# A change to a kernel

A Trainium2 kernel in raw Bass. Each change is traced through the code before it is run; then its result is given, and at the end why.

## The inputs

From the reference program:

~~~python
kernel_name = 'mk_sandwich_d1_jaxref_r8_f89b91'
~~~

The reference program's inputs, by name, type and shape:

~~~text
L0_attn_x: float32 [16, 512, 128]
L0_attn_Wq: float32 [128, 128]
L0_attn_Wk: float32 [128, 128]
L0_attn_Wv: float32 [128, 128]
L0_attn_Wo: float32 [128, 128]
L0_ffn_wqkv: float32 [2, 128, 1536]
L0_ffn_q_scale: float32 [2, 64]
L0_ffn_k_scale: float32 [2, 64]
L0_ffn_wo: float32 [2, 512, 128]
L0_ffn_ln_g: float32 [2, 128]
L0_ffn_ln_b: float32 [2, 128]
L0_ffn_w1: float32 [2, 128, 682]
L0_ffn_b1: float32 [2, 682]
L0_ffn_w2: float32 [2, 341, 128]
L0_ffn_b2: float32 [2, 128]
~~~

## The kernel

This version passes the check below. Parts that the changes do not touch are left out, as marked.

~~~python
from contextlib import ExitStack
import numpy as np
import concourse.bass as bass
from concourse import mybir
B, T, D = 16, 512, 128
P = 128
NT = T // P
STREAMS = 2
ROUNDS = B // STREAMS
LA_HEADS, LA_DH = 16, 8
GROUPS, SLOTS = 4, 4
DEPTH, HEADS, DH, WIN = 2, 8, 64, 64
INNER = HEADS * DH
# ... lines 14 to 20 left out
VW = DH + 1
# ... lines 22 to 28 left out
def _constants():
# ... lines 30 to 54 left out
    q, k = np.arange(WIN)[:, None], np.arange(WIN)[None, :]
    own, before = np.where(k <= q, 0, MASKED), np.where(k >= q, 0, MASKED)
    later = np.concatenate([np.concatenate([own, before], 1), np.concatenate([before, own], 1)], 0)
    first = later.copy()
    first[:WIN, WIN:] = MASKED
    put("mask_first", np.tile(first, (1, 4)))
    put("mask_later", np.tile(later, (1, 4)))
    idx = np.arange(0, DH, 2, dtype=f)
    inv = (f(1.0) / f(10000.0) ** (idx / f(DH))).astype(f)
    t = np.arange(T, dtype=f)
    ang = (t[:, None] * inv[None, :]).astype(f)
    base = ((idx + f(0.4 * DH)) / f(1.4 * DH)).astype(f)
    scale = (base[None, :] ** ((t - T // 2) / f(WIN // 2))[:, None]).astype(f)
    c, s = np.cos(ang), np.sin(ang)
    put("q_cos", rows(np.concatenate([c * scale, c * scale], 1)))
    put("q_sin", rows(np.concatenate([-s * scale, s * scale], 1)))
    put("k_cos", rows(np.concatenate([c / scale, c / scale], 1)))
    put("k_sin", rows(np.concatenate([-s / scale, s / scale], 1)))
    return np.concatenate(parts, 1)
CONSTANTS = _constants()
NCONST = CONST_COLS["mask_first"][0]
NSETUP = CONSTANTS.shape[1] - NCONST
class Step:
    def __init__(self, kind, s, l=0, j=0, n=0):
        self.kind, self.s, self.l, self.j, self.n = kind, s, l, j, n
    def moved(self, by):
        return Step(self.kind, self.s, self.l, self.j, self.n + by)
SPAN = {"qkv_tile": 4.2, "yt": 0.53, "awo": 1.5, "h": 1.5, "sh": 4, "h2t": 1.5, "w1": 7.2, "w2": 3.5, "ln_in": 1.18,
        "norm_in": 2, "ln_attn": 1.5, "norm_attn": 1.5, "ln_mid": 2.55, "norm_mid": 1.4, "ln_ffn": 3,
        "norm_ffn": 1.4, "ln_out": 4.2, "norm_out": 1.4}
LAG = {"phi": 0.85, "at": 1.67, "as": 2.79, "ao": 3.3, "qkt": 1.7, "pt": 1.56, "o": 2.34, "ot": 3.09, "wo": 4.27}
ROUND = 282
PHASES = [{"before": (9.0, 16.9), "linear": (20.7, 54.4), "after": (27.2, 62.6), "qkv0": (62.7, 89.9),
           "attn0": (87.2, 142.4), "ffn0": (142.4, 187.9), "qkv1": (182.8, 229.0), "attn1": (224.7, 262.0),
           "ffn1": (266.2, 281.3)},
          {"before": (93.5, 98.8), "linear": (98.8, 148.9), "after": (145.4, 146.3), "qkv0": (148, 176.9),
           "attn0": (176.8, 214.1), "ffn0": (214.1, 229), "qkv1": (229, 281.8), "attn1": (269.5, 327.7),
           "ffn1": (335.9, 363.9)}]
# ... lines 93 to 98 stand in the diff
def one_by_one(s, l, kinds):
    out, at = [], 0.0
    for kind in kinds:
        out.append((at, Step(kind, s, l)))
        at += SPAN[kind]
    return out, at
def pipelined(s, l, kinds, count):
    out = [(j + LAG.get(kind, 0), Step(kind, s, l, j)) for kind in kinds for j in range(count)]
    return out, count + LAG.get(kinds[-1], 0)
def phase(s, name):
    if name == "before":
        return one_by_one(s, 0, ("ln_in", "norm_in", "yt"))
    if name == "linear":
        return pipelined(s, 0, ("aqkv", "phi", "at", "as", "ao"), NT)
    if name == "after":
        return one_by_one(s, 0, ("awo", "ln_attn", "norm_attn", "ln_mid", "norm_mid"))
    l = int(name[-1])
    if name.startswith("qkv"):
        before, t0 = one_by_one(s, l, ("h",))
        tiles, t1 = pipelined(s, l, ("qkv", "qkt"), NT)
        per_tile = SPAN["qkv_tile"]
        return before + [(t0 + t * per_tile, x) for t, x in tiles], t0 + (t1 + 0.5) * per_tile
    if name.startswith("attn"):
        out, _ = pipelined(s, l, ("s", "pt", "o"), UNITS)
        for kind in ("ot", "wo"):
            out += [(2 * j + 1 + LAG[kind], Step(kind, s, l, j)) for j in range(NT)]
        return out, UNITS + LAG["wo"]
    kinds = ("sh", "ln_ffn", "norm_ffn", "h2t", "w1", "w2") + (("ln_out", "norm_out") if l == DEPTH - 1 else ())
    return one_by_one(s, l, kinds)
def window(engine):
    placed = []
    for s in range(STREAMS):
        at = latest = -1.0
        for name, (start, end) in PHASES[s].items():
            steps, whole = phase(s, name)
            if name.startswith("attn"):
                at = latest = -1.0
            for t, step in sorted(steps, key=lambda x: (x[0], -x[1].j)):
# ... lines 137 to 145 left out
def banks_of(steps, count):
    free, banks = [0.0] * BANKS, {}
    for turn in range(2):
        for time, step in steps:
# ... lines 150 to 156 left out
LN_ORDER = {"ln_in": 0, "ln_attn": 1, "ln_mid": 2, "ln_ffn": 3, "ln_out": 5}
LN_ORDER.update({k.replace("ln_", "norm_"): n for k, n in LN_ORDER.items()})
def order_of(step):
    if step.kind in LN_ORDER:
        return LN_ORDER[step.kind] + (step.l if step.kind.endswith("_ffn") else 0)
    return step.l * tiles_of(step.kind) + step.j
def tiles_of(kind):
    if kind in ("s", "pt", "o"):
        return UNITS
    if kind in ("qkv", "qkt", "ot", "wo", "aqkv", "phi", "at", "as", "ao"):
        return NT
    return 1
def steps_of(kind):
    if kind in LN_ORDER:
        return 6
    return tiles_of(kind) * (DEPTH if kind in ("h", "qkv", "qkt", "s", "pt", "o", "ot", "wo", "sh", "h2t", "w1", "w2") else 1)
class Signal:
    def __init__(self, nc, ctx, name, kind, incs=1, per_inc=1, steps=None):
        self.steps = steps_of(kind) if steps is None else steps
        self.incs, self.per_inc = incs, per_inc
        self.sems = [ctx.enter_context(nc.semaphore(f"{name}_{s}")) for s in range(STREAMS)]
    def start(self):
        return self.steps * self.incs * self.per_inc
    def of(self, step):
        return self.sems[step.s]
    def at(self, i, step, k=None, back=0, order=None):
        k = self.incs if k is None else k
        order = order_of(step) if order is None else order
        fixed = (((step.n + 1) * self.steps + order - back) * self.incs + k) * self.per_inc
        return self.sems[step.s], i.times(self.start()) + fixed
class Round:
    def __init__(self, eng, i):
        self.eng, self.i, self.kept = eng, i, {}
    def times(self, by):
        if isinstance(self.i, int):
            return self.i * by
        if by not in self.kept:
            self.kept[by] = self.eng.snap(self.i * by)
        return self.kept[by]
def build(nc, x, wq, wk, wv, wo_la, wqkv, q_scale, k_scale, wo, ln_g, ln_b, w1, b1, w2, b2, consts, out):
# ... lines 197 to 200 left out
    with ctx:
# ... lines 202 to 213 left out
        wqkv_sb = sb("wqkv_sb", [P, DEPTH, 2, 3 * INNER], f16)
        wo_sb = sb("wo_sb", [P, DEPTH, PAIRS, D])
        w1_sb = sb("w1_sb", [P, DEPTH, 2, 2 * HID], f16)
        w2_sb = sb("w2_sb", [P, DEPTH, 3, D])
        b2_rows = sb("b2_rows", [P, DEPTH, D])
        b1_cols = sb("b1_cols", [P, DEPTH, 2, 3])
        ln_cols = sb("ln_cols", [P, DEPTH, 2])
        rope = sb("rope", [P, DEPTH, 4, NT * DH])
# ... lines 222 to 226 left out
        v_rows = [sb(f"v_rows{s}", [P, NT, HEADS, VW]) for s in range(STREAMS)]
        v_even = [sb(f"v_even{s}", [P, NT, HEADS, VW]) for s in range(STREAMS)]
# ... lines 229 to 257 left out
        o_rows = sb("o_rows", [P, INNER])
        o_cols = sb("o_cols", [P, INNER])
        h2_rows = sb("h2_rows", [P, NT, D])
        h2_whole = h2_rows[:, :, :].rearrange("p j d -> p (j d)")
        h2_cols = sb("h2_cols", [P, 2, T], f16)
        hidden = sb("hidden", [P, 3, T])
        def k_windows(of, ahead, first):
            ap = of[..., first:first + WIN]
            return bass.AP(tensor=ap.tensor, offset=ap.offset, ap=[*ap.ap[:-1], [ODD + ahead, 2], list(ap.ap[-1])])
        def turned_keys(copy, st, b, half):
            rows = slice(half * DH, (half + 1) * DH)
            return copy(k_windows(k_cols[st.s][rows, :, half, :], WIN, st.j * WIN),
                        bank[b[0]][rows, :].rearrange("p (c e n) -> p c e n", c=PAIRS, e=2))
        bank = [ctx.enter_context(nc.psum_tensor(f"bank{b}", [P, 512], f32)) for b in range(BANKS)]
        def signal(name, kind, incs=1, per_inc=1, steps=None):
            return Signal(nc, ctx, name, kind, incs, per_inc, steps)
        pe_yt = signal("pe_yt", "yt")
        pe_aqkv = signal("pe_aqkv", "aqkv")
        pe_at = signal("pe_at", "at")
        pe_as = signal("pe_as", "as", GROUPS)
        pe_ao = signal("pe_ao", "ao")
        pe_awo = signal("pe_awo", "awo")
        pe_h = signal("pe_h", "h")
        pe_qkv = signal("pe_qkv", "qkv", 3)
        pe_qkt = signal("pe_qkt", "qkt", 2)
        pe_s = signal("pe_s", "s")
        pe_pt = signal("pe_pt", "pt")
        pe_o = signal("pe_o", "o")
        pe_ot = signal("pe_ot", "ot")
        pe_wo = signal("pe_wo", "wo")
        pe_sh = signal("pe_sh", "sh")
        pe_h2t = signal("pe_h2t", "h2t")
        pe_w1 = signal("pe_w1", "w1", 6)
        pe_w2 = signal("pe_w2", "w2")
        act_yt = signal("act_yt", "yt")
        act_av = signal("act_av", "aqkv")
        act_slots = signal("act_slots", "as")
# ... lines 295 to 301 stand in the diff
        act_pt = signal("act_pt", "pt")
        act_ot = signal("act_ot", "ot")
        act_h2x = signal("act_h2x", "sh")
        act_h2t = signal("act_h2t", "h2t", 2)
        act_gelu = signal("act_gelu", "w1", 3)
        dve_ln = signal("dve_ln", "ln_in", 4 + 4 + 1 + 4)
        dve_arope = signal("dve_arope", "aqkv", 2)
        dve_aphi = signal("dve_aphi", "aqkv", 2)
        dve_sm = signal("dve_sm", "as", GROUPS)
        dve_ao = signal("dve_ao", "ao", 3)
        dve_state = signal("dve_state", "ao", 2, steps=NT - 1)
        dve_xmid = signal("dve_xmid", "ln_attn", steps=1)
        dve_rope = signal("dve_rope", "qkv", 4)
        dve_k_rotated = signal("dve_k_rotated", "qkv")
        dve_ss = signal("dve_ss", "qkv", 2)
        dve_k = signal("dve_k", "qkt")
        dve_max = signal("dve_max", "s", 2)
        dve_on = signal("dve_on", "o", 2)
        dve_h = signal("dve_h", "h", 2)
        dve_h2t = signal("dve_h2t", "h2t")
        dve_wo = signal("dve_wo", "wo")
        dve_h2 = signal("dve_h2", "sh")
        dve_u = signal("dve_u", "w1", 3)
        dve_w2 = signal("dve_w2", "w2")
        dve_out = signal("dve_out", "ln_out", steps=1)
        pool_rstd = signal("pool_rstd", "ln_in")
        pool_qexp = signal("pool_qexp", "at")
        pool_ar = signal("pool_ar", "aqkv")
# ... lines 330 to 342 stand in the diff
            "w2": [(dve_w2, 1)],
        }
        banks_by_name = banks_of(window("tensor"), {kind: len(of) for kind, of in RELEASED.items()})
        def plan(steps, users):
            taken, users = [], dict(users)
            for step in steps:
                mine = []
                for b, readers in zip(banks_by_name[name_of(step)], RELEASED.get(step.kind, [])):
                    mine.append((b, users.get(b, [])))
                    last = Step("norm_attn", step.s, n=step.n) if step.kind == "awo" else step
                    users[b] = [(sig, k, last) for sig, k in zip(readers[::2], readers[1::2])]
                taken.append(mine)
            return taken, users
        def one_round_on(users):
            return {b: [(sig, k, st.moved(-1)) for sig, k, st in u] for b, u in users.items()}
        def rounds_of(engine):
            body = [x for _, x in window(engine)]
            return ([x for x in body if x.n == 0],
                    body,
                    [x for x in body if x.n < 0])
        first_steps, body_steps, last_steps = rounds_of("tensor")
        first_plan, first_users = plan(first_steps, {})
        _, body_users = plan(body_steps, {})
        before = {b: one_round_on(body_users).get(b, []) + one_round_on(first_users).get(b, []) for b in range(BANKS)}
        body_plan, _ = plan(body_steps, before)
        last_plan, _ = plan(last_steps, before)
        def whole_program(eng, engine, run):
            first, body, last = rounds_of(engine)
            run(Round(eng, 0), first)
            with eng.Fori(1, ROUNDS) as i:
                run(Round(eng, i), body)
            run(Round(eng, ROUNDS), last)
        setup_const = room[:, 4 * D:4 * D + NSETUP]
        whole_wqkv = [q_cols[l][:, :, :].rearrange("p c n -> p (c n)")[:, 0:3 * INNER] for l in range(DEPTH)]
        whole_w1 = [room[:, 4 * D + NSETUP + l * 2 * HID:4 * D + NSETUP + (l + 1) * 2 * HID] for l in range(DEPTH)]
        qk_scale = room[:, 4 * D + NSETUP + DEPTH * 2 * HID:4 * D + NSETUP + DEPTH * 2 * (HID + DH)].rearrange(
            "p (l w c) -> p l w c", l=DEPTH, w=2)
# ... lines 380 to 382 left out
        LOADS = 2 + 4 + DEPTH * (1 + 1 + 1 + 1 + 1 + 1 + 6 + 2 + 2)
        with nc.Block() as block:
            @block.sync
            def _(sp):
                sp.dma_start(const[:, :], consts[:, 0:NCONST]).then_inc(loaded, 16)
                sp.dma_start(setup_const, consts[:, NCONST:NCONST + NSETUP]).then_inc(loaded, 16)
                for n, w in enumerate((wq, wk, wv, wo_la)):
                    sp.dma_start(room[:, n * D:(n + 1) * D], w).then_inc(loaded, 16)
                for l in range(DEPTH):
                    sp.dma_start(whole_wqkv[l], wqkv[l]).then_inc(loaded, 16)
                    sp.dma_start(wo_sb[:, l, :, :], wo[l].rearrange("(c p) n -> p c n", p=P)).then_inc(loaded, 16)
                    sp.dma_start(whole_w1[l], w1[l]).then_inc(loaded, 16)
                    sp.dma_start(w2_sb[:, l, 0:2, :], w2[l, 0:256, :].rearrange("(c p) n -> p c n", p=P)).then_inc(loaded, 16)
                    sp.dma_start(w2_sb[0:HID - 256, l, 2, :], w2[l, 256:HID, :]).then_inc(loaded, 16)
                    sp.dma_start(b2_rows[:, l, :], b2[l:l + 1, :].to_broadcast([P, D])).then_inc(loaded, 16)
                    for half in range(2):
                        for c, (at, n) in enumerate(HID_CHUNKS):
                            sp.dma_start(b1_cols[0:n, l, half, c:c + 1],
                                         b1[l, half * HID + at:half * HID + at + n].unsqueeze(1)).then_inc(loaded, 16)
                    sp.dma_start(ln_cols[:, l, 0:1], ln_g[l].unsqueeze(1)).then_inc(loaded, 16)
                    sp.dma_start(ln_cols[:, l, 1:2], ln_b[l].unsqueeze(1)).then_inc(loaded, 16)
                    sp.dma_start(qk_scale[:, l, 0, :], q_scale[l:l + 1, :].to_broadcast([P, DH])).then_inc(loaded, 16)
                    sp.dma_start(qk_scale[:, l, 1, :], k_scale[l:l + 1, :].to_broadcast([P, DH])).then_inc(loaded, 16)
                for sig in every:
                    for sem in sig.sems:
                        sp.sem_inc(sem, sig.start())
            @block.gpsimd
            def _(pool):
                for s in range(STREAMS):
                    pool.memset(k_cols[s][:, :, :, :], 0.0)
                    pool.memset(v_rows[s][:, :, :, :], 1.0)
# ... lines 414 to 423 left out
            def _(act):
                act.wait_ge(loaded, 16 * LOADS)
                for l in range(DEPTH):
# ... lines 427 to 429 left out
            def _(dve):
                dve.wait_ge(loaded, 16 * LOADS)
                for l in range(DEPTH):
                    for c, (_, n) in enumerate(HID_CHUNKS):
                        of = b1_cols[0:n, l, 0, c:c + 1]
                        dve.tensor_scalar(of, of, W_SCALE, None, ALU.mult)
                    for n, (whole, halves) in enumerate(((whole_wqkv[l], wqkv_sb[:, l, :, :]),
                                                         (whole_w1[l], w1_sb[:, l, :, :]))):
                        dve.wait_ge(halved, 2 * l + n + 1)
                        dve.scalar_tensor_tensor(out=halves[:, 1, :], in0=whole, scalar=W_SCALE, in1=halves[:, 0, :],
                                                 op0=ALU.mult, op1=ALU.subtract)
                dve.tensor_copy(ident_h[:, :], ident)
                dve.tensor_copy(mask_h[:, 0, :], cst("mask_first"))
                dve.tensor_copy(mask_h[:, 1, :], cst("mask_later"))
                for l in range(DEPTH):
                    for w, (names, by) in enumerate(((("q_cos", "q_sin"), QK_SCALE), (("k_cos", "k_sin"), 1.0))):
                        sc = qk_scale[:, l, w, :].rearrange("p (a b) -> p a b", a=2)
                        for c, name in enumerate(names):
                            scales = sc[:, ::-1, :] if c else sc
                            for j in range(NT):
                                dve.scalar_tensor_tensor(
                                    out=rope[:, l, 2 * w + c, j * DH:(j + 1) * DH].rearrange("p (a b) -> p a b", a=2),
                                    in0=cst(name)[:, j * DH:(j + 1) * DH].rearrange("p (a b) -> p a b", a=2),
                                    scalar=by, in1=scales, op0=ALU.mult, op1=ALU.mult)
                for s in range(STREAMS):
                    dve.memset(v_even[s][:, 1:NT, :, :], 1.0)
                    dve.memset(v_even[s][0:WIN, 0, :, :], 1.0)
                    dve.memset(v_even[s][WIN:P, 0, :, :], 0.0)
                dve.wait_ge(turned, 1)
                dve.tensor_copy(w_la[:, :], bank[0][:, 0:3 * D])
                dve.tensor_copy(wo_la_t[:, :], bank[0][:, 3 * D:4 * D])
        with nc.Block() as block:
            @block.sync
            def _(sp):
                def load(i, s, n):
                    st = Step("ln_in", s, n=n)
                    sp.wait_ge(*out_stored.at(i, st, back=1, order=0))
                    sp.dma_start(x_io[s][:, :, :], x[bass.ds(i.i * STREAMS + n * STREAMS + s, 1), :, :].rearrange(
                        "o (j p) d -> p (o j) d", p=P)).then_inc(x_loaded.of(st), 16)
                def store(i, s, n):
                    st = Step("ln_out", s, n=n)
# ... lines 471 to 488 stand in the diff
            def _(pe):
                def take(i, banks, use):
                    b, users = banks[use]
                    for sig, k, st in users:
                        pe.wait_ge(*sig.at(i, st, k, order=0 if sig.steps == 1 else None))
                    return bank[b]
                def yt(i, st, banks):
                    to = take(i, banks, 0)
                    pe.wait_ge(*dve_ln.at(i, Step("ln_in", st.s, n=st.n)))
                    for j in range(NT):
                        mm = pe.transpose(to[:, j * P:(j + 1) * P], y_rows[:, j, :], ident)
                    mm.then_inc(pe_yt.of(st), 1)
                def aqkv(i, st, banks):
                    to = take(i, banks, 0)
                    pe.wait_ge(*act_yt.at(i, Step("yt", st.s, n=st.n)))
                    pe.matmul(to[:, 0:3 * D], y_cols[:, st.j * P:(st.j + 1) * P], w_la[:, :],
                              start=True, stop=True).then_inc(pe_aqkv.of(st), 1)
                def at(i, st, banks):
                    to = take(i, banks, 0)
                    pe.wait_ge(*dve_aphi.at(i, Step("aqkv", st.s, 0, st.j, st.n)))
                    for w in range(2):
                        mm = pe.transpose(to[:, w * P:(w + 1) * P], la_phi[:, st.j, w * D:(w + 1) * D], ident)
                    mm.then_inc(pe_at.of(st), 1)
                def scores_linear(i, st, banks):
                    a = st.j % 2
                    pe.wait_ge(*pool_qexp.at(i, Step("at", st.s, 0, st.j, st.n)))
                    for g in range(GROUPS):
                        to = take(i, banks, g)
                        rows = slice(32 * g, 32 * g + 32)
                        pe.matmul(to[:, :], la_qk_cols[rows, a, P:2 * P],
                                  la_qexp[rows, a, :, :].rearrange("p s q -> p (s q)"),
                                  start=True, stop=True).then_inc(pe_as.of(st), 1)
                def out_linear(i, st, banks):
                    j, a = st.j, st.j % 2
                    to = take(i, banks, 0)
                    pe.wait_ge(*act_av.at(i, Step("aqkv", st.s, 0, j, st.n)))
# ... lines 525 to 532 left out
                    if j > 0:
                        pe.wait_ge(*dve_state.at(i, st, order=j - 1))
# ... lines 535 to 565 left out
                def qkv(i, st, banks):
                    pe.wait_ge(*act_h.at(i, Step("h", st.s, st.l, 0, st.n)))
                    for w in range(3):
                        to = take(i, banks, w)
                        for n, (x_half, w_half) in enumerate(PASSES):
                            if x_half == 1 and w == 0:
                                pe.wait_ge(*dve_h.at(i, Step("h", st.s, st.l, 0, st.n)))
# ... lines 573 to 576 left out
                def qkt(i, st, banks):
                    a = st.j % 2
                    qkv_step = Step("qkv", st.s, st.l, st.j, st.n)
                    for n, w in enumerate((1, 0)):
                        to = take(i, banks, n)
                        pe.wait_ge(*pool_qk.at(i, qkv_step, 1 + n))
                        for c in range(PAIRS):
                            mm = pe.transpose(to[:, c * P:(c + 1) * P], qk_t[:, a, w, 0, c * P:(c + 1) * P], ident)
                        mm.then_inc(pe_qkt.of(st), 1)
                def scores(i, st, banks):
                    j, g = st.j // 2, st.j % 2
                    to = take(i, banks, 0)
                    tile = Step("qkt", st.s, st.l, j, st.n)
                    if g == 0:
                        pe.wait_ge(*act_q.at(i, tile))
                        pe.wait_ge(*dve_k.at(i, tile))
                        pe.wait_ge(*act_k.at(i, tile))
                    pe.matmul(to[:, :], ident_h[:, :], mask_h[:, min(j, 1), :], start=True, stop=False,
                              skip_group_check=True)
                    for c in range(2):
                        pair = 2 * g + c
                        for w in range(2):
                            first = j * WIN
                            keys = k_windows(k_cols[st.s][:, pair, :, :], w * WIN, first)
                            mm = pe.matmul(to[w * WIN:(w + 1) * WIN, c * 256:(c + 1) * 256],
                                           q_cols[st.s][:, pair, j * P + w * WIN:j * P + (w + 1) * WIN], keys,
                                           start=False, stop=True, skip_group_check=True)
                    mm.then_inc(pe_s.of(st), 1)
                def turn_probs(i, st, banks):
                    to = take(i, banks, 0)
                    pe.wait_ge(*act_p.at(i, Step("s", st.s, st.l, st.j, st.n)))
                    for n in range(4):
                        mm = pe.transpose(to[:, n * P:(n + 1) * P], probs[:, st.j % 3, n * P:(n + 1) * P], ident)
                    mm.then_inc(pe_pt.of(st), 1)
                def mix(i, st, banks):
                    j, g = st.j // 2, st.j % 2
                    to = take(i, banks, 0)
# ... lines 614 to 619 stand in the diff
                            values = (v_even if w == 0 else v_rows)[st.s]
                            mm = pe.matmul(to[w * WIN:(w + 1) * WIN, n * VW:(n + 1) * VW],
                                           probs_t[:, st.j % 2, n * P + w * WIN:n * P + (w + 1) * WIN],
                                           values[:, j, 4 * g + n, :], start=True, stop=True)
                    mm.then_inc(pe_o.of(st), 1)
                def turn_out(i, st, banks):
                    to = take(i, banks, 0)
                    pe.wait_ge(*dve_on.at(i, Step("o", st.s, st.l, 2 * st.j + 1, st.n)))
                    for c in range(PAIRS):
                        mm = pe.transpose(to[:, c * P:(c + 1) * P], o_rows[:, c * P:(c + 1) * P], ident)
                    mm.then_inc(pe_ot.of(st), 1)
                def project(i, st, banks):
                    to = take(i, banks, 0)
                    pe.wait_ge(*act_ot.at(i, Step("ot", st.s, st.l, st.j, st.n)))
                    for c in range(PAIRS):
                        mm = pe.matmul(to[:, 0:D], o_cols[:, c * P:(c + 1) * P], wo_sb[:, st.l, c, :],
                                       start=(c == 0), stop=(c == PAIRS - 1))
                    mm.then_inc(pe_wo.of(st), 1)
                def shift(i, st, banks):
                    to = take(i, banks, 0)
                    pe.wait_ge(*dve_wo.at(i, Step("wo", st.s, st.l, NT - 1, st.n)))
                    pe.matmul(to[:, 0:NT * DH], cst("shift"), x_res[st.s][:, :, DH:D], start=True, stop=True)
                    pe.matmul(to[:, DH:NT * DH], cst("wrap"), x_res[st.s][:, 0:NT - 1, DH:D],
                              start=False, stop=True, skip_group_check=True).then_inc(pe_sh.of(st), 1)
                def h2t(i, st, banks):
                    to = take(i, banks, 0)
                    pe.wait_ge(*dve_ln.at(i, Step("ln_ffn", st.s, st.l, 0, st.n)))
                    for j in range(NT):
                        mm = pe.transpose(to[:, j * P:(j + 1) * P], h2_rows[:, j, :], ident)
                    mm.then_inc(pe_h2t.of(st), 1)
                def up(i, st, banks):
                    pe.wait_ge(*act_h2t.at(i, Step("h2t", st.s, st.l, 0, st.n), 1))
                    for half in (1, 0):
                        for c, (at_, n) in enumerate(HID_CHUNKS):
                            to = take(i, banks, c + 3 * (1 - half))
                            for p, (x_half, w_half) in enumerate(PASSES):
# ... lines 656 to 669 left out
                does = {"yt": yt, "aqkv": aqkv, "at": at, "as": scores_linear, "ao": out_linear, "awo": awo, "h": h,
                        "qkv": qkv, "qkt": qkt, "s": scores, "pt": turn_probs, "o": mix, "ot": turn_out,
                        "wo": project, "sh": shift, "h2t": h2t, "w1": up, "w2": down}
                def run(i, steps, planned):
                    for st, banks in zip(steps, planned):
                        if st.kind in does:
                            does[st.kind](i, st, banks)
                run(Round(pe, 0), first_steps, first_plan)
                with pe.Fori(1, ROUNDS) as i:
                    run(Round(pe, i), body_steps, body_plan)
                run(Round(pe, ROUNDS), last_steps, last_plan)
            @block.scalar
            def _(act):
                def copy(to, of):
                    return act.activation(to, of, ACT.Copy)
                def scaled(to, of):
                    return act.activation(to, of, ACT.Copy, scale=1 / W_SCALE)
                def yt(i, st, b):
                    act.wait_ge(*pe_yt.at(i, st))
                    copy(y_cols[:, :], bank[b[0]][:, :]).then_inc(act_yt.of(st), 1)
                def aqkv(i, st, b):
                    act.wait_ge(*pe_aqkv.at(i, st))
                    copy(la_v[:, st.j, :], bank[b[0]][:, 2 * D:3 * D]).then_inc(act_av.of(st), 1)
                def slots_linear(i, st, b):
                    slots = la_vslot[:, st.j % 2, :, :].rearrange("p (g s) w -> p g (s w)", g=GROUPS)
                    values = la_v[:, st.j, :].rearrange("p (g s e) -> p g s e", g=GROUPS, s=SLOTS)
                    act.wait_ge(*act_av.at(i, Step("aqkv", st.s, 0, st.j, st.n)))
                    act.wait_ge(*pe_ao.at(i, Step("ao", st.s, 0, st.j, st.n), back=2))
                    for sl in range(SLOTS):
                        ins = copy(slots[:, :, sl * 32 + sl * LA_DH:sl * 32 + (sl + 1) * LA_DH],
                                   values[:, :, sl, :])
                    ins.then_inc(act_slots.of(st), 1)
                def exp_linear(i, st, b):
                    a = st.j % 2
                    act.wait_ge(*pool_ar.at(i, st))
                    act.activation(la_tb[:, a, :], la_ta[:, a, :], ACT.Exp).then_inc(act_aexp.of(st), 1)
                def at(i, st, b):
                    act.wait_ge(*pe_at.at(i, st))
                    act.wait_ge(*pe_ao.at(i, Step("ao", st.s, 0, st.j, st.n), back=2))
                    copy(la_qk_cols[:, st.j % 2, :], bank[b[0]][:, 0:2 * P]).then_inc(act_at.of(st), 1)
                def h(i, st, b):
                    act.wait_ge(*pe_h.at(i, st))
                    copy(h_cols[0:DH, 0, :], bank[b[0]][0:DH, :]).then_inc(act_h.of(st), 1)
                    copy(h_cols[DH:P, 0, 1:T], bank[b[0]][DH:P, 0:T - 1]).then_inc(act_h.of(st), 1)
                def qkv(i, st, b):
                    a = st.j % 2
                    act.wait_ge(*dve_ss.at(i, st, 1, back=1))
                    for w in range(2):
                        act.wait_ge(*pe_qkv.at(i, st, w + 1))
                        act.activation(qk_sq[:, w * INNER:(w + 1) * INNER], bank[b[w]][:, :],
                                       ACT.Square).then_inc(act_qkv.of(st), 1)
# ... lines 721 to 733 stand in the diff
                    act.wait_ge(*pe_qkt.at(i, st, 2))
                    copy(q_cols[st.s][:, :, st.j * P:(st.j + 1) * P],
                         bank[b[1]][:, :].rearrange("p (c n) -> p c n", c=PAIRS)).then_inc(act_q.of(st), 1)
                def exps(i, st, b):
                    j, g = st.j // 2, st.j % 2
                    act.wait_ge(*dve_max.at(i, st))
                    act.wait_ge(*pe_pt.at(i, st, back=3))
                    for n in range(4):
                        act.activation(probs[:, st.j % 3, n * P:(n + 1) * P], bank[b[0]][:, n * P:(n + 1) * P], ACT.Exp,
                                       bias=s_bias[st.s][:, st.j, n:n + 1],
                                       scale=qk_rnorm[st.s][:, j, 4 * g + n:4 * g + n + 1]).then_inc(act_p.of(st), 1)
                def probs_turned(i, st, b):
                    act.wait_ge(*pe_pt.at(i, st))
                    act.wait_ge(*pe_o.at(i, st, back=2))
                    copy(probs_t[:, st.j % 2, :], bank[b[0]][:, :]).then_inc(act_pt.of(st), 1)
                def out_turned(i, st, b):
                    act.wait_ge(*pe_ot.at(i, st))
                    act.wait_ge(*pe_wo.at(i, st, back=1))
                    copy(o_cols[:, :], bank[b[0]][:, :]).then_inc(act_ot.of(st), 1)
                def shifted(i, st, b):
                    act.wait_ge(*dve_wo.at(i, Step("wo", st.s, st.l, NT - 1, st.n)))
                    copy(h2_rows[:, :, 0:DH], x_res[st.s][:, :, 0:DH]).then_inc(act_h2x.of(st), 1)
                def h2t(i, st, b):
                    act.wait_ge(*pe_h2t.at(i, st))
                    for to in (h2_cols[:, 0, :], h2_whole):
                        act.activation(to, bank[b[0]][:, :], ACT.Identity, bias=ln_cols[:, st.l, 1:2],
                                       scale=ln_cols[:, st.l, 0:1]).then_inc(act_h2t.of(st), 1)
                def gelus(i, st, b):
                    for c, (_, n) in enumerate(HID_CHUNKS):
                        act.wait_ge(*pe_w1.at(i, st, c + 1))
                        act.activation(hidden[0:n, c, :], bank[b[c]][0:n, :], ACT.Gelu, scale=1 / W_SCALE,
                                       bias=b1_cols[0:n, st.l, 1, c:c + 1]).then_inc(act_gelu.of(st), 1)
                does = {"yt": yt, "aqkv": aqkv, "phi": exp_linear, "at": at, "as": slots_linear, "h": h, "qkv": qkv, "qkt": qkt, "s": exps,
                        "pt": probs_turned, "ot": out_turned, "sh": shifted, "h2t": h2t, "w1": gelus}
                def run(i, steps):
                    for st in steps:
                        if st.kind in does:
                            does[st.kind](i, st, banks_by_name[name_of(st)])
                whole_program(act, "scalar", run)
            @block.vector
            def _(dve):
# ... lines 775 to 791 left out
                def ln_in(i, st, b):
                    dve.wait_ge(*x_loaded.at(i, st, order=0))
# ... lines 794 to 804 left out
                def ln_mid(i, st, b):
                    dve.wait_ge(*dve_xmid.at(i, st, order=0))
# ... lines 807 to 816 left out
                def ln_out(i, st, b):
                    dve.wait_ge(*dve_w2.at(i, Step("w2", st.s, DEPTH - 1, 0, st.n)))
                    stats(i, st, lambda j: x_res[st.s][:, j, :])
                def norm_out(i, st, b):
# ... lines 821 to 858 left out
                def out_linear(i, st, b):
                    s, j, of = st.s, st.j, bank[b[0]]
                    dve.wait_ge(*pe_ao.at(i, st))
                    if j < NT - 1:
                        dve.wait_ge(*dve_state.at(i, st, back=1, order=j))
                        dve.tensor_tensor(la_tmp[:, :], of[:, 256:512], cst("block"),
                                          ALU.mult).then_inc(dve_state.of(st), 1)
                        dve.wait_ge(*dve_state.at(i, st, 1, order=j))
# ... lines 867 to 876 left out
                def lower_h(i, st, b):
                    dve.wait_ge(*act_h.at(i, st))
                    dve.tensor_tensor(h_cols[0:DH, 1, :], bank[b[0]][0:DH, :], h_cols[0:DH, 0, :],
                                      ALU.subtract).then_inc(dve_h.of(st), 1)
                    dve.tensor_tensor(h_cols[DH:P, 1, 1:T], bank[b[0]][DH:P, 0:T - 1], h_cols[DH:P, 0, 1:T],
                                      ALU.subtract).then_inc(dve_h.of(st), 1)
# ... lines 883 to 886 left out
                def rope_softmax(i, st, b):
                    s, l, j, a = st.s, st.l, st.j, st.j % 2
                    dve.wait_ge(*pe_qkt.at(i, Step("qkt", s, l, j, st.n), back=2))
                    dve.wait_ge(*act_qkv.at(i, st, 2))
                    dve.wait_ge(*pool_rnorm.at(i, st, back=NT))
                    dve.tensor_reduce(qk_ss[s][:, j, :], qk_sq.rearrange("p (h c) -> p h c", c=DH), AX.X,
# ... lines 893 to 896 left out
                    for w in (1, 0):
                        of = bank[b[w]][:, :]
                        cos = rope[:, l, 2 * w, j * DH:(j + 1) * DH]
                        sin = rope[:, l, 2 * w + 1, j * DH:(j + 1) * DH].rearrange("p (t c) -> p t c", t=2)
                        dve.tensor_tensor(qk_t[:, a, w, 0, :].rearrange("p (h c) -> p h c", c=DH),
                                          of.rearrange("p (h c) -> p h c", c=DH),
                                          cos.unsqueeze(1).to_broadcast([P, HEADS, DH]),
                                          ALU.mult).then_inc(dve_rope.of(st), 1)
                        dve.tensor_tensor(
                            qk_t[:, a, w, 1, :].rearrange("p (h t c) -> p h t c", t=2, c=DH // 2),
                            of.rearrange("p (h t c) -> p h t c", t=2, c=DH // 2)[:, :, ::-1, :],
                            sin.unsqueeze(1).to_broadcast([P, HEADS, 2, DH // 2]),
                            ALU.mult).then_inc(dve_rope.of(st), 1)
                    dve.wait_ge(*dve_rope.at(i, st, 2))
# ... lines 911 to 915 left out
                def maxima(i, st, b):
# ... lines 917 to 922 left out
                    if g == 0:
                        dve.wait_ge(*pool_rnorm.at(i, Step("qkv", st.s, st.l, j, st.n)))
# ... lines 925 to 928 left out
                def divide(i, st, b):
# ... lines 930 to 933 left out
                    dve.reciprocal(o_rden[st.s][:, st.j, :], of[:, :, DH]).then_inc(dve_on.of(st), 1)
# ... lines 935 to 937 left out
                    dve.tensor_tensor(
                        o_rows[:, g * 256:(g + 1) * 256].rearrange("p (h c) -> p h c", c=DH), of[:, :, 0:DH],
                        o_rden[st.s][:, st.j, :].unsqueeze(2).to_broadcast([P, 4, DH]), ALU.mult).then_inc(dve_on.of(st), 1)
# ... lines 941 to 944 left out
                def shifted(i, st, b):
                    dve.wait_ge(*pe_sh.at(i, st))
                    dve.tensor_copy(h2_rows[:, :, DH:D], bank[b[0]][:, 0:NT * DH].rearrange(
# ... lines 948 to 962 left out
                does = {"ln_in": ln_in, "ln_attn": ln_attn, "ln_mid": ln_mid, "ln_ffn": ln_ffn, "ln_out": ln_out,
                        "norm_in": norm_in, "norm_attn": norm_attn, "norm_mid": norm_mid, "norm_ffn": norm_ffn,
                        "norm_out": norm_out, "phi": phi_linear, "h": lower_h, "h2t": lower_h2,
                        "aqkv": rope_linear, "as": mask_linear, "ao": out_linear, "qkv": rope_softmax,
                        "qkt": keys_turned, "s": maxima, "o": divide, "wo": add_attention, "sh": shifted,
                        "w1": gate, "w2": add_ffn}
                def run(i, steps):
                    for st in steps:
                        if st.kind in does:
                            of = Step("awo", st.s) if st.kind in ("ln_attn", "norm_attn") else st
                            does[st.kind](i, st, banks_by_name[name_of(of)])
                whole_program(dve, "vector", run)
            @block.gpsimd
            def _(pool):
# ... lines 977 to 994 left out
                def rotate_softmax(i, st):
                    s, j, a = st.s, st.j, st.j % 2
                    heads = lambda t: t.rearrange("p (h c) -> p h c", c=DH)
# ... lines 998 to 1001 left out
                    inverse_norms(slice(HEADS, 2 * HEADS))
                    pool.wait_ge(*pool_rnorm.at(i, st, 1))
                    pool.wait_ge(*dve_k_rotated.at(i, st))
                    pool.tensor_tensor(heads(qk_t[:, a, 1, 0, :]), heads(qk_t[:, a, 1, 0, :]),
                                       qk_rnorm[s][:, j, HEADS:2 * HEADS].unsqueeze(2).to_broadcast([P, HEADS, DH]),
                                       ALU.mult).then_inc(pool_qk.of(st), 1)
                    pool.wait_ge(*dve_rope.at(i, st, 4))
                    pool.tensor_tensor(qk_t[:, a, 0, 0, :], qk_t[:, a, 0, 0, :], qk_t[:, a, 0, 1, :],
                                       ALU.add).then_inc(pool_qk.of(st), 1)
                    inverse_norms(slice(0, HEADS))
# ... lines 1012 to 1017 left out
                does = {"aqkv": rotate_linear, "at": expand, "qkv": rotate_softmax, "sh": bias}
                does.update({k: rstd for k in LN_ORDER if k.startswith("ln_")})
                def run(i, steps):
                    for st in steps:
                        if st.kind in does:
                            does[st.kind](i, st)
                whole_program(pool, "gpsimd", run)
# ... lines 1025 to 1037 left out
~~~

## The check

Each version is built for the chip and then run in the instruction-level simulator with its race detector on. The run must end, and the outputs must be finite and agree with the reference within bounds. A version can fail by a data race, a semaphore race, a deadlock, NaN or inf, wrong values, a read of memory that it has not written, or a refusal by the build. The simulator fills memory that was never written with NaN and refuses most reads of bytes that still belong to an earlier tile.

## Change 1, to the kernel above

~~~diff
--- before.py
+++ after.py
@@ -93,6 +93,7 @@
 BEHIND = {"tensor": {},
           "vector": {"qkv": 2.5, "s": 1.5, "o": 0.5, "w1": 2.72, "aqkv": 1.35, "qkt": 0.5, "wo": 0.5},
           "scalar": {"qkv": 1, "s": 2.5, "pt": 0.77, "ot": 0.3, "qkt": 0.5, "w1": 1, "aqkv": 0.68, "as": 0.4},
+          "sync": {"ln_in": -5, "qkv": 2.5, "norm_out": 2},
           "gpsimd": {"qkv": 3, "aqkv": 1.27, "ln_attn": 0.7, "sh": 0.74}}
 HOLD = {"yt": 1.8, "aqkv": 6, "at": 1.8, "as": 3.5, "ao": 4, "awo": 5.04, "h": 2, "qkv": 6, "qkt": 2.04, "s": 6.0,
         "pt": 1.5, "o": 2, "ot": 1.8, "wo": 1.5, "sh": 2.4, "h2t": 2, "w1": 8, "w2": 3}
@@ -295,7 +296,7 @@
         act_aexp = signal("act_aexp", "aqkv")
         act_at = signal("act_at", "at")
         act_h = signal("act_h", "h", 2)
-        act_qkv = signal("act_qkv", "qkv", 5)
+        act_qkv = signal("act_qkv", "qkv", 3)
         act_k = signal("act_k", "qkt")
         act_q = signal("act_q", "qkt")
         act_p = signal("act_p", "s", 4)
@@ -330,13 +331,18 @@
         pool_rnorm = signal("pool_rnorm", "qkv", 2)
         pool_qk = signal("pool_qk", "qkv", 2)
         pool_b2 = signal("pool_b2", "sh")
+        v_moved_0 = signal("v_moved_0", "qkv", 2, 16, steps=DEPTH)
+        v_moved_1 = signal("v_moved_1", "qkv", 2, 16, steps=DEPTH)
+        v_moved_2 = signal("v_moved_2", "qkv", 2, 16, steps=DEPTH)
+        v_moved_3 = signal("v_moved_3", "qkv", 2, 16, steps=DEPTH)
+        v_moved = (v_moved_0, v_moved_1, v_moved_2, v_moved_3)
         x_loaded = signal("x_loaded", "ln_in", 1, 16, steps=1)
         out_stored = signal("out_stored", "ln_out", 1, 16, steps=1)
         every = [v for v in list(locals().values()) if isinstance(v, Signal)]
         RELEASED = {
             "yt": [(act_yt, 1)], "aqkv": [(dve_arope, 2)], "at": [(act_at, 1)],
             "as": [(dve_sm, g + 1) for g in range(GROUPS)], "ao": [(dve_ao, 3)], "awo": [(dve_ln, 13)],
-            "h": [(dve_h, 2)], "qkv": [(dve_rope, 4), (dve_rope, 2), (act_qkv, 5)],
+            "h": [(dve_h, 2)], "qkv": [(dve_rope, 4), (dve_rope, 2), (act_qkv, 3)],
             "qkt": [(dve_k, 1, act_k, 1), (act_q, 1)], "s": [(act_p, 4)], "pt": [(act_pt, 1)], "o": [(dve_on, 2)],
             "ot": [(act_ot, 1)], "wo": [(dve_wo, 1)], "sh": [(dve_h2, 1)], "h2t": [(act_h2t, 2)],
             "w1": [(act_gelu, c + 1) for c in range(3)] + [(dve_u, c + 1) for c in range(3)],
@@ -471,18 +477,25 @@
                     sp.wait_ge(*dve_out.at(i, st, order=0))
                     sp.dma_start(out[bass.ds(i.i * STREAMS + n * STREAMS + s, 1), :, :].rearrange(
                         "o (j p) d -> p (o j) d", p=P), x_io[s][:, :, :]).then_inc(out_stored.of(st), 16)
-                first = Round(sp, 0)
-                load(first, 0, 0)
-                load(first, 1, 0)
-                store(first, 0, 0)
-                with sp.Fori(1, ROUNDS) as counter:
-                    i = Round(sp, counter)
-                    load(i, 0, 0)
-                    store(i, 1, -1)
-                    load(i, 1, 0)
-                    store(i, 0, 0)
+                def move_values(i, st):
+                    of, to = v_rows[st.s], v_even[st.s]
+                    sp.wait_ge(*act_qkv.at(i, st))
+                    if st.j < NT - 1:
+                        sp.dma_start(to[0:WIN, st.j, :, :], of[0:WIN, st.j, :, :]).then_inc(v_moved[st.j].of(st), 16)
+                        sp.dma_start(to[WIN:P, st.j + 1, :, :], of[WIN:P, st.j, :, :]).then_inc(v_moved[st.j].of(st), 16)
+                    else:
+                        for heads in (slice(0, 4), slice(4, 8)):
+                            sp.dma_start(to[0:WIN, st.j, heads, :], of[0:WIN, st.j, heads, :]).then_inc(v_moved[st.j].of(st), 16)
+                def run(i, steps):
+                    for st in steps:
+                        if st.kind == "ln_in":
+                            load(i, st.s, st.n)
+                        elif st.kind == "qkv":
+                            move_values(i, st)
+                        elif st.kind == "norm_out":
+                            store(i, st.s, st.n)
+                whole_program(sp, "sync", run)
                 last = Round(sp, ROUNDS)
-                store(last, 1, -1)
                 for s in range(STREAMS):
                     sp.wait_ge(*out_stored.at(last, Step("ln_out", s, n=-1), order=0))
             @block.tensor
@@ -614,6 +627,9 @@
                     tile = Step("qkv", st.s, st.l, j, st.n)
                     if g == 0:
                         pe.wait_ge(*act_qkv.at(i, tile))
+                        pe.wait_ge(*v_moved[j].at(i, tile, order=st.l))
+                        if j > 0:
+                            pe.wait_ge(*v_moved[j - 1].at(i, tile, order=st.l))
                     pe.wait_ge(*act_pt.at(i, Step("pt", st.s, st.l, st.j, st.n)))
                     for n in range(4):
                         for w in range(2):
@@ -721,13 +737,6 @@
                     act.wait_ge(*pe_qkv.at(i, st, 3))
                     values = bank[b[2]][:, :].rearrange("p (h d) -> p h d", h=HEADS)
                     scaled(v_rows[st.s][:, st.j, :, 0:DH], values).then_inc(act_qkv.of(st), 1)
-                    if st.j < NT - 1:
-                        scaled(v_even[st.s][0:WIN, st.j, :, 0:DH], values[0:WIN]).then_inc(act_qkv.of(st), 1)
-                        scaled(v_even[st.s][WIN:P, st.j + 1, :, 0:DH], values[WIN:P]).then_inc(act_qkv.of(st), 1)
-                    else:
-                        for heads in (slice(0, 4), slice(4, 8)):
-                            scaled(v_even[st.s][0:WIN, st.j, heads, 0:DH],
-                                   values[0:WIN, heads, :]).then_inc(act_qkv.of(st), 1)
                 def qkt(i, st, b):
                     act.wait_ge(*pe_qkt.at(i, st, 1))
                     turned_keys(copy, st, b, 1).then_inc(act_k.of(st), 1)
~~~

### Trace

1. The diff, hunk by hunk.
- `BEHIND` gains "sync", with offsets for ln_in (-5), qkv (2.5) and norm_out (2).
- `act_qkv` goes from 5 increments to 3 per qkv step.
- Four signals `v_moved_0..3` are added (incs=2, per_inc=16, steps=DEPTH), with the tuple `v_moved`. The release of qkv's third bank becomes `(act_qkv, 3)`.
- The sync program is driven by `whole_program(sp, "sync", run)`. `move_values` copies `v_rows` to `v_even` by two DMAs per tile.
- PE `mix` waits on `v_moved[j]` and, for j>0, `v_moved[j-1]`.
- ACT's two `scaled` writes into `v_even` go.

2. Increments of `act_qkv`. ACT's qkv does two `ACT.Square` increments, then one on the `v_rows` write: 3. `at()` takes k=incs=3 by default, so PE and sync wait for all three. DVE waits k=2, the Squares, unchanged. The third PSUM bank is read only by the `v_rows` write, increment 3, and the release says 3. `start()` becomes 8*3=24, and the same number scales the rounds. Lines 573 to 576, 911 to 915 and 998 to 1001 are left out; nothing is assumed of them.

3. Are the new semaphores initialised? `every` collects `locals().values()` that are `Signal`. The tuple is not one, but `v_moved_0..3` are locals defined before it, so each is raised by start()=2*2*16=64. Semaphore count: 18 pe, 15 act, 20 dve, 6 pool, 2 io, 4 new = 65 signals, 130 semaphores plus a few, against the 256 on the core, of which some are reserved.

4. Values waited on. Round 0, l=0, n=0: ((1*2+0)*2+2)*16=96; the semaphore is 64+32=96 after both DMAs. l=1: 128. A step with n=-1 at i=1, l=1: ((0+1)*2+2)*16+64=128, the same. Middle round i=4, n=0, l=0: 96+256=352, and 64+4*64+32=352. Last, i=8, n=-1, l=1: 64+512=576=64+8*64. All agree.

5. Can a partial count meet a wait? Two DMAs share one semaphore, and the Trainium skill's DMA page warns that a shared count can be filled by a later DMA's early completions. Here the only wait is for the sum of both. The next pair on `v_moved[j]` is issued after `act_qkv` of the next layer, which follows `pe_qkv`, which PE issues after the mix that waited on the full count. No later increment can fill in.

6. Contents of `v_even`. Tile j rows 0:64 come from `of[0:WIN, st.j]` and rows 64:128 of tile j+1 from `of[WIN:P, st.j]`, as the removed activations did. The copy now takes all VW=65 columns. Column 64 of `v_rows` is 1.0 from `pool.memset(v_rows..., 1.0)` in the first Block, and ACT writes only 0:DH, so ones arrive where ones stood. Tile 0 rows 64:128 keep the 0.0 memset, as no DMA names them. j=3 covers heads 0:4 and 4:8 of rows 0:64. Scaling by 1/W_SCALE is already in `v_rows`. Both tensors use the same default dtype, so no cast is asked of HWDGE; partitions are dim 0 only.

7. Reads by PE. Tile j of `v_even` needs pairs j and j-1; both are waited for at g==0, and g==1 follows on PE's queue. For j=0 the upper half needs none. `v_rows` itself is covered by `act_qkv`, count 3.

8. Overwrites. Could ACT write `v_rows` of layer 1 while the layer 0 DMA still reads? ACT waits for `pe_qkv(st, 3)`; PE places qkv1 of stream 0 at 182.8, after attn0 ends at 142.4, whose mixes waited on `v_moved`. Stream 1: attn0 ends 214.1, qkv1 starts 229. Across rounds: stream 0 262 against 282+62.7, stream 1 327.7 against 282+148. DMA writes to `v_even` against PE's earlier reads go through the same chain, via sync's `act_qkv` wait. Ordered.

9. Sync order, by the phase times (the placing lines 137 to 145 are left out). norm_out of stream 0: 266.2+24.8/26.2*15.1=280.5, plus 2 = 282.5, past ROUND=282, which would make it n=-1 near 0.5. ln_in of stream 0 is 9-5=4. Then qkv0 moves of stream 0 about 66.7 to 79.1, norm_out of stream 1 about 82.4 (n=-1), ln_in of stream 1 88.5, stream 1 qkv0 moves 152 to 165, stream 0 qkv1 188 to 209, stream 1 qkv1 234 to 258.5.

10. Does load precede the store it waits for? load at i=1 wants `out_stored` 16*(0+1)+16=32, the round 0 store. At 0.5 the store comes before the load at 4; for stream 1, 82.4 before 88.5. Had the wrap left stream 0's store at n=0, it would close the previous trip, still earlier.

11. Can a blocked sync queue close a cycle? Moves of attn0 stream 0 are queued by 79.1 and PE's mixes begin after 87.2; stream 1: 165 before 176.8; then 209 before 224.7, and 258.5 before 269.5. Store 1 at 82.4 sits behind stream 0 moves, which need stream 0's qkv0 work, itself not in need of load 1 (yt of stream 1 is at about 98). Load 0 sits behind qkv1 moves of stream 1, which PE reaches at 256 of the former round. Each awaited event listed here lies earlier in planned time than its waiter, so no cycle shows.

12. Ends of the loop. First takes n==0, body i=1..7 all, last n<0 at i=8: each store runs 8 times. The index at i=8, n=-1 is 16-2+s, 14 or 15, inside B=16. Final waits ask `out_stored` for 128+16=144 = 16+8*16. The v_moved DMAs are all consumed by PE waits before the end.

13. Registers. `times` keeps one value per distinct `by`. PE already uses 64 through `act_p` (4*16); 24 replaces 40. Sync uses 16, 24 and 1.

14. Weighing. No fault follows from the printed lines. The riskiest access is the DMA write of `v_even` read by PE, closed by `pe.wait_ge(*v_moved[j]...)` and its j-1 companion. What remains open is the unseen placing code in `window` for "sync". The forecast is a pass.

Verdict before the run: it passes the check (chance of passing: 87 in 100).

### Result

The version passed the check. It also gave the right result on a Trainium2 chip.

## Why change 1 passed

A near version failed with a semaphore race:

~~~text
SemaphoreRace: PE (I-934) waits for semaphore $218 v_moved_0 >= 288, which can be met by SP (I-320) (incremented it to 272), SP (I-321) (incremented it to 288) and also by SP (I-329) (incremented it to 368), SP (I-330) (incremented it to 384): on hardware the wait may pass after either.
~~~

From that version to this one:

~~~diff
--- before.py
+++ after.py
@@ -332,5 +332,9 @@
         pool_qk = signal("pool_qk", "qkv", 2)
         pool_b2 = signal("pool_b2", "sh")
-        v_moved = signal("v_moved", "qkv", 2, 16)
+        v_moved_0 = signal("v_moved_0", "qkv", 2, 16, steps=DEPTH)
+        v_moved_1 = signal("v_moved_1", "qkv", 2, 16, steps=DEPTH)
+        v_moved_2 = signal("v_moved_2", "qkv", 2, 16, steps=DEPTH)
+        v_moved_3 = signal("v_moved_3", "qkv", 2, 16, steps=DEPTH)
+        v_moved = (v_moved_0, v_moved_1, v_moved_2, v_moved_3)
         x_loaded = signal("x_loaded", "ln_in", 1, 16, steps=1)
         out_stored = signal("out_stored", "ln_out", 1, 16, steps=1)
@@ -478,9 +482,9 @@
                     sp.wait_ge(*act_qkv.at(i, st))
                     if st.j < NT - 1:
-                        sp.dma_start(to[0:WIN, st.j, :, :], of[0:WIN, st.j, :, :]).then_inc(v_moved.of(st), 16)
-                        sp.dma_start(to[WIN:P, st.j + 1, :, :], of[WIN:P, st.j, :, :]).then_inc(v_moved.of(st), 16)
+                        sp.dma_start(to[0:WIN, st.j, :, :], of[0:WIN, st.j, :, :]).then_inc(v_moved[st.j].of(st), 16)
+                        sp.dma_start(to[WIN:P, st.j + 1, :, :], of[WIN:P, st.j, :, :]).then_inc(v_moved[st.j].of(st), 16)
                     else:
                         for heads in (slice(0, 4), slice(4, 8)):
-                            sp.dma_start(to[0:WIN, st.j, heads, :], of[0:WIN, st.j, heads, :]).then_inc(v_moved.of(st), 16)
+                            sp.dma_start(to[0:WIN, st.j, heads, :], of[0:WIN, st.j, heads, :]).then_inc(v_moved[st.j].of(st), 16)
                 def run(i, steps):
                     for st in steps:
@@ -624,5 +628,7 @@
                     if g == 0:
                         pe.wait_ge(*act_qkv.at(i, tile))
-                        pe.wait_ge(*v_moved.at(i, tile))
+                        pe.wait_ge(*v_moved[j].at(i, tile, order=st.l))
+                        if j > 0:
+                            pe.wait_ge(*v_moved[j - 1].at(i, tile, order=st.l))
                     pe.wait_ge(*act_pt.at(i, Step("pt", st.s, st.l, st.j, st.n)))
                     for n in range(4):
~~~

The weakest place is PE's wait before it reads `v_even`, because several value DMAs are in flight on one queue. The near version gave all tiles of a stream one `v_moved` semaphore. It started at 8\*2\*16 = 256, and PE's first wait, for tile 0, was 288. The message says that SP I-320 and I-321 (272, 288) can meet it, and so can I-329 and I-330 (368, 384). By the count, the second pair is likely tile 3's: the pairs end at 288, 320, 352 and 384. `move_values` issues them without waiting for tile 0's DMAs to finish. The DMA skill page states the rule: DMAs finish independently, so a later DMA's increments can fill a shared count.

Here `.then_inc(v_moved[st.j].of(st), 16)` gives each tile its own semaphore. Only its two DMAs lie between 64 and 96, and PE waits for 96, their sum. The next pair on it belongs to the next layer. That pair waits for `act_qkv`, behind `pe_qkv`, which by the phase times PE issues after the mix that waited. A cumulative count no longer covers tile j-1, which fills rows `WIN:P` of `v_even` tile j. `pe.wait_ge(*v_moved[j - 1].at(i, tile, order=st.l))` states that cover again; PE already waited for the same value before its mix of tile j-1.

The trace in hindsight. Step 5 decided it: each wait asks for the sum of the only two DMAs on its semaphore, and the next pair is held back through `act_qkv`. Step 7 adds the j-1 wait. Recounted and right: 64, 96, 128, 352 and 576 for `v_moved`, 32 and 144 for `out_stored`, 65 signals, and the sync times of step 9. Steps 8 to 11 rested on planned times while the placing code of `window` is left out, and the 4\*16 of step 13 rests on the unprinted `UNITS`. The pass settles the sync order and the absence of a deadlock in the simulator; the chip run gave the right result.

To carry over. When copies move to DMAs whose tiles are in flight together, check that no later DMA can add to the semaphore before the wait on it has passed, unless that DMA's increment is ordered after the increments that the wait counts. When one cumulative count is split per tile, check that every tile's DMA that fills the bytes the reader reads is still covered, for example by a wait on that tile's semaphore, there or earlier on the reader's queue, or by a chain of waits.
